# A change to a kernel

A Trainium2 kernel in raw Bass. Each change is traced through the code before it is run; then its result is given, and at the end why.

## The inputs

The reference program's inputs, by name, type and shape:

~~~text
x: float32 [4, 512, 512]
ctx_512: float32 [4, 512, 128]
mask_SxS2_bk1: bool [512, 512]
mask_BxS2_bf0: bool [4, 512]
g_xattn: float32 [1]
g_ffn: float32 [1]
L0_xattn_Wq: float32 [128, 128]
L0_xattn_bq: float32 [128]
L0_xattn_Wk: float32 [128, 128]
L0_xattn_bk: float32 [128]
L0_ffn_w_gate: float32 [2048, 512]
L0_ffn_w_up: float32 [2048, 512]
L0_ffn_w_down: float32 [512, 2048]
~~~

## The kernel

This version passes the check below. Parts that the changes do not touch are left out, as marked.

~~~python
from contextlib import ExitStack
import numpy as np
import concourse.bass as bass
from concourse import mybir
F32 = mybir.dt.float32
F16 = mybir.dt.float16
BF16 = mybir.dt.bfloat16
U8 = mybir.dt.uint8
ALU = mybir.AluOpType
ACT = mybir.ActivationFunctionType
AX = mybir.AxisListType
P = 128
B, S, D = 4, 512, 512
H = 128
I = 2048
TILES = S // P
T = B * TILES
KD = D // P
KI = I // P
NC = I // 512
CH = KD * 512
NH = 4
WARM = 8
EPS_LN = 1e-5
EPS_Q = 1e-5
QMAX = 127.0
LOW = 1536.0
ROUND = 1.5 * 2.0 ** 23
MAGIC = ROUND + float(0x6600)
MASKED = -1.5e35
NEG = -3.4028234663852886e38
SCALING = float(H) ** -0.5
GROUPS = [(0, 2), (2, 4), (4, 8), (8, 12), (12, 16)]
# ... lines 34 to 37 left out
def flamingo_block(nc, x, ctxT, attn_mask, pad_mask, gains, wqT, wkT, biases, w_gate, w_up, w_down, out):
    stack = ExitStack()
    with stack:
        def sb(name, shape, dt=F32):
            return stack.enter_context(nc.sbuf_tensor(name, shape, dt))
        def pb(name, shape, dt=F32):
            return stack.enter_context(nc.psum_tensor(name, shape, dt))
        def sem(name):
            return stack.enter_context(nc.semaphore(name))
# ... lines 47 to 63 left out
        nround_c = sb("nround_c", [P, 1])
# ... lines 65 to 105 left out
        inv2 = sb("inv2", [P, T])
        out_scale = sb("out_scale", [P, T])
        xqT = sb("xqT", [P, 2, TILES, KD, P], BF16)
        hid = sb("hid", [P, NH, I])
# ... lines 110 to 116 left out
        pA = pb("pA", [P, 512])
        pT16 = [p[:, :].bitcast(F16).rearrange("p (k t) -> p k t", t=P) for p in pT]
        pA16 = pA[:, :].bitcast(F16).rearrange("p (k t) -> p k t", t=P)
        first_banks = [pA, pT[0], pT[1], pU[0]]
# ... lines 121 to 144 left out
        down_k_done = sem("down_k_done")
        w_round_pool = sem("w_round_pool")
        w_round_dve = sem("w_round_dve")
        w_ready = sem("w_ready")
        q_done = sem("q_done")
        k_done = sem("k_done")
        q_ready = sem("q_ready")
# ... lines 152 to 158 left out
        scored = sem("scored")
# ... lines 160 to 186 left out
        xqT_ready = sem("xqT_ready")
# ... lines 188 to 194 left out
        inv2_ready = sem("inv2_ready")
        oscale_ready = sem("oscale_ready")
        hq_act = sem("hq_act")
        hq_dve = sem("hq_dve")
        hidT_done = sem("hidT_done")
        hidT_ready = sem("hidT_ready")
        down_half = sem("down_half")
        final_ready = sem("final_ready")
        HQ_BY = ["VA" if t < TILES or t % TILES == 1 or t == T - 1 else "AA" for t in range(T)]
        def hq_count(who, t, h):
            return "".join(HQ_BY)[:2 * t + h + 1].count(who)
        stages = [stage_a, stage_b, stage_a]
        ternary = [gate_w, up_w, down_w]
        w_dram = [w_gate, w_up, w_down]
        ABS_BY = ["AVAA", "AVAV", "AVAV"]
        ROUND_BY = ["VPVP", "PPPP", "PPPP"]
        def count(table, who, m, n):
            return "".join(table)[:NC * m + n + 1].count(who)
        block = stack.enter_context(nc.Block())
        @block.sync
        def _(sp):
            def load_x(g):
                t0, t1 = GROUPS[g]
                b, j0, j1 = t0 // TILES, t0 % TILES, (t1 - 1) % TILES + 1
                if b >= 2:
                    sp.wait_ge(w_ready, NC + b - 1)
                dst = x01[:, t0:t1, :] if b < 2 else x23[:, t0 - 2 * TILES:t1 - 2 * TILES, :]
                src = x[b, j0 * P:j1 * P, :].rearrange("(j p) d -> p j d", p=P)
                sp.dma_start(dst, src).then_inc(x_loaded[g], 16)
            def load_ctx(b):
                if b >= 2:
                    sp.wait_ge(k_done, b - 1)
                sp.dma_start(ctx_s[:, b % 2, :], ctxT[b]).then_inc(ctx_loaded[b], 16)
            def load_w(m, n):
                if m == 2:
                    sp.wait_ge(w_ready, n + 1)
                sp.dma_start(stages[m][:, n, :], w_dram[m][n]).then_inc(w_loaded[NC * m + n], 16)
            def store(t):
                sp.wait_ge(final_ready, t + 1)
                b, j = divmod(t, TILES)
                sp.dma_start(out[b, j * P:(j + 1) * P, :], xt(t)).then_inc(stored, 16)
            load_ctx(0)
            load_x(0)
            sp.dma_start(pad_u8, pad_mask.broadcast_to([P, B * S])).then_inc(mask_loaded, 16)
            sp.dma_start(attn_u8, attn_mask).then_inc(mask_loaded, 16)
            load_w(0, 0)
            load_w(0, 1)
# ... lines 242 to 254 left out
            for t in range(T):
                store(t)
            sp.wait_ge(stored, 16 * T)
        @block.gpsimd
        def _(pool):
            def pad_mask_bias(b0, b1):
                pool.tensor_scalar(pad_bias[:, b0:b1, :], pad_u8[:, b0 * S:b1 * S].rearrange("p (b t) -> p b t", t=S),
                                   MASKED, 1.0, ALU.mult, ALU.mult).then_inc(bias_made, 1)
            def attn_mask_bias(j0, j1):
                pool.tensor_scalar(attn_bias[:, j0:j1, :], attn_u8[:, j0 * S:j1 * S].rearrange("p (j t) -> p j t", t=S),
                                   MASKED, 1.0, ALU.mult, ALU.mult).then_inc(bias_made, 1)
            def mask(t):
                b, j = divmod(t, TILES)
                if t >= 2:
                    pool.wait_ge(masked, t - 1)
                pool.tensor_tensor(mask_bias[:, t % 2, :], attn_bias[:, j, :], pad_bias[:, b, :], ALU.add)\
                    .then_inc(mask_ready, 1)
            def rstd(g):
                t0, t1 = GROUPS[g]
                pool.wait_ge(stats1_done, t1)
                pool.tensor_scalar(ve1[:, t0:t1], mv1[:, t0:t1, 1], EPS_LN, 1.0, ALU.add, ALU.mult)\
                    .then_inc(ve1_done, 1)
                pool.wait_ge(ve1_done, g + 1)
                pool.tensor_tensor(rstd1[:, t0:t1], ve1[:, t0:t1], halves[:, 1:2].broadcast_to([P, t1 - t0]),
                                   ALU.pow).then_inc(rstd1_ready, 1)
            def residual1(t):
                probs_t = probs[:, t % TILES, :]
                pool.wait_ge(rgate_ready, group_of(t) + 1)
                pool.tensor_scalar(probs_t, probs_t, rgate[:, t:t + 1], 1.0, ALU.mult, ALU.mult).then_inc(gated, 1)
                pool.wait_ge(gated, t - TILES + 1)
                pool.tensor_tensor(xt(t), probs_t, xt(t), ALU.add).then_inc(x2_pool, 1)
            def std2(p):
                t0, t1 = pair(p)
                pool.wait_ge(stats2_done, t1)
                pool.tensor_scalar(ve2[:, t0:t1], mv2[:, t0:t1, 1], EPS_LN, 1.0, ALU.add, ALU.mult)\
                    .then_inc(ve2_done, 1)
                pool.wait_ge(ve2_done, p + 1)
                pool.tensor_tensor(sd2[:, t0:t1], ve2[:, t0:t1], halves[:, 0:1].broadcast_to([P, 2]),
                                   ALU.pow).then_inc(std2_ready, 1)
                pool.tensor_tensor(rs2[:, t0:t1], ve2[:, t0:t1], halves[:, 1:2].broadcast_to([P, 2]),
                                   ALU.pow).then_inc(std2_ready, 1)
            def centre(t):
                pool.wait_ge(stats2_done, t + 1)
                pool.tensor_scalar(probs[:, t % TILES, :], xt(t), mv2[:, t, 0:1], -1.0, ALU.subtract, ALU.mult)\
                    .then_inc(xm_pool, 1)
            def quantise_x(t):
                pool.wait_ge(ninv1_ready, t // 2 + 1)
                pool.wait_ge(xm_pool, t - TILES + 1)
                pool.tensor_scalar(probs[:, t % TILES, :], probs[:, t % TILES, :], ninv1[:, t:t + 1], MAGIC,
                                   ALU.mult, ALU.add).then_inc(xq_pool, 1)
            def gate_scales(p):
                t0, t1 = pair(p)
                pool.wait_ge(den1_done, p + 1)
                pool.wait_ge(std2_ready, 2 * p + 2)
                pool.tensor_tensor(xs[:, t0:t1], den1[:, t0:t1], rs2[:, t0:t1], ALU.mult).then_inc(xs_done, 1)
                if p == 0:
                    pool.wait_ge(ws127_done, 1)
                pool.wait_ge(xs_done, p + 1)
                pool.tensor_scalar(act_g[:, t0:t1], xs[:, t0:t1], ws127[:, 0:1], 1.0, ALU.mult, ALU.mult)\
                    .then_inc(act_g_ready, 1)
            def up_scales(p):
                t0, t1 = pair(p)
                if p == 0:
                    pool.wait_ge(ws127_done, 2)
                pool.tensor_scalar(act_u[:, t0:t1], xs[:, t0:t1], ws127[:, 1:2], 1.0, ALU.mult, ALU.mult)\
                    .then_inc(act_u_done, 1)
                pool.wait_ge(act_u_done, p + 1)
                pool.tensor_scalar(act_e[:, t0:t1], act_u[:, t0:t1], 1.0 / EPS_Q, 1.0, ALU.mult, ALU.mult)\
                    .then_inc(act_e_ready, 1)
            def weight_round(m, n):
                pool.wait_ge(winv_done, m + 1)
                pool.tensor_scalar(stages[m][:, n, :], stages[m][:, n, :], winv[:, m:m + 1], ROUND,
                                   ALU.mult, ALU.add).then_inc(w_round_pool, 1)
            def scale_out(t):
                if t == 0:
                    pool.wait_ge(down_k_done, 1)
                pool.wait_ge(den2_done, t + 1)
                pool.tensor_scalar(out_scale[:, t:t + 1], den2[:, t:t + 1], act_u[:, t:t + 1], down_k[:, :],
                                   ALU.mult, ALU.mult).then_inc(oscale_ready, 1)
            pool.memset(ones[:, :], 1.0).then_inc(consts, 1)
            pool.memset(round_c[:, :], ROUND).then_inc(consts, 1)
            pool.memset(nround_c[:, :], -ROUND).then_inc(consts, 1)
            pool.memset(magic_c[:, :], MAGIC).then_inc(consts, 1)
            pool.memset(halves[:, 0:1], 0.5).then_inc(consts, 1)
            pool.memset(halves[:, 1:2], -0.5).then_inc(consts, 1)
# ... lines 340 to 357 left out
            mask(3)
            rstd(1)
            std2(0)
            weight_round(0, 1)
            gate_scales(0)
            weight_round(0, 3)
            mask(4)
            mask(5)
            std2(1)
            gate_scales(1)
            for n in range(NC):
                weight_round(1, n)
            up_scales(0)
            up_scales(1)
            rstd(2)
            mask(6)
            mask(7)
            for n in range(NC):
                weight_round(2, n)
            scale_out(0)
            residual1(4)
            residual1(5)
            centre(4)
            centre(5)
            std2(2)
            residual1(6)
            residual1(7)
            scale_out(1)
            quantise_x(4)
            quantise_x(5)
            gate_scales(2)
            up_scales(2)
            centre(6)
            centre(7)
            std2(3)
            quantise_x(6)
            quantise_x(7)
            gate_scales(3)
            up_scales(3)
            scale_out(2)
            rstd(3)
            mask(8)
            mask(9)
            scale_out(3)
            for t in range(TILES, T):
                s, b = t % TILES, t // TILES
                a = TILES * (b + 1)
# ... lines 405 to 438 left out
        def _(act):
            def weight_abs(m, n):
                act.wait_ge(w_loaded[NC * m + n], 16)
                act.activation(ternary[m][:, n, :, :].rearrange("p k n -> p (k n)"), stages[m][:, n, :], ACT.Abs,
                               accum_out=abs_part[:, m, n:n + 1]).then_inc(abs_act, 1)
            def weight_sign(m, n):
                if ROUND_BY[m][n] == "P":
                    act.wait_ge(w_round_pool, count(ROUND_BY, "P", m, n))
                else:
                    act.wait_ge(w_round_dve, count(ROUND_BY, "V", m, n))
                act.activation(ternary[m][:, n, :, :].rearrange("p k n -> p (k n)"), stages[m][:, n, :], ACT.Sign,
                               bias=nround_c[:, :]).then_inc(w_ready, 1)
            def q_copy(b):
                act.wait_ge(q_done, b + 1)
                if b >= 2:
                    act.wait_ge(score_done, TILES * (b - 1))
                act.activation(qT[:, b % 2, :], pA[:, :], ACT.Identity, scale=SCALING, bias=bqs[:, :])\
                    .then_inc(q_ready, 1)
            def k_copy(b):
                act.wait_ge(k_done, b + 1)
                act.activation(kT[:, b % 2, :], pA[:, :], ACT.Identity, bias=bias_s[:, 1:2]).then_inc(k_ready, 1)
            def exp(t):
                act.wait_ge(negb_ready, group_of(t) + 1)
                act.activation(probs[:, t % TILES, :], probs[:, t % TILES, :], ACT.Exp, scale=rstd1[:, t:t + 1],
                               bias=negb[:, t:t + 1], accum_out=sums[:, t:t + 1]).then_inc(exp_done, 1)
            def centre(t):
                act.wait_ge(stats2_done, t + 1)
                act.activation(probs[:, t % TILES, :], xt(t), ACT.Identity, scale=-1.0,
                               bias=mv2[:, t, 0:1]).then_inc(xm_act, 1)
            def quantise_x(t):
                act.wait_ge(ninv1_ready, t // 2 + 1)
                act.activation(probs[:, t % TILES, :], probs[:, t % TILES, :], ACT.Identity,
                               scale=ninv1[:, t:t + 1], bias=magic_c[:, :]).then_inc(xq_act, 1)
            def silu(t, n):
                c = NC * t + n
                if n == 0:
                    if t % 2 == 0:
                        act.wait_ge(act_g_ready, t // 2 + 1)
                    if t >= NH:
                        act.wait_ge(hidT_done, 2 * (t - NH) + 2)
                    if t == NH - 1:
                        act.wait_ge(bias_made, 4)
                act.wait_ge(gate_done, c + 1)
                act.activation(hid[:, t % NH, n * 512:(n + 1) * 512], pG[n % 2][:, :], ACT.Silu,
                               scale=act_g[:, t:t + 1]).then_inc(silu_done, 1)
            def quantise_hidden(t, h):
                act.wait_ge(inv2_ready, t + 1)
                part = hid[:, t % NH, h * 1024:(h + 1) * 1024]
                act.activation(part, part, ACT.Identity, scale=inv2[:, t:t + 1], bias=magic_c[:, :])\
                    .then_inc(hq_act, 1)
            def copy_hiddenT(t, h):
                act.wait_ge(hidT_done, 2 * t + h + 1)
                if t:
                    act.wait_ge(down_half, 2 * (t - 1) + h + 1)
                act.activation(hidT[:, 8 * h:8 * h + 8, :], pT16[h], ACT.Copy, bias=-LOW).then_inc(hidT_ready, 1)
            act.dma_start(wq_s[:, :], wqT).then_inc(wq_loaded, 16)
            act.dma_start(bias_s[:, :], biases).then_inc(bias_loaded, 16)
# ... lines 496 to 500 left out
            q_copy(0)
            k_copy(0)
            weight_abs(0, 0)
            exp(0)
            exp(1)
            weight_abs(0, 2)
            centre(0)
            centre(1)
            weight_abs(0, 3)
            act.wait_ge(consts, 6)
            quantise_x(0)
            quantise_x(1)
            weight_sign(0, 0)
            exp(2)
            exp(3)
            weight_sign(0, 1)
            silu(0, 0)
            weight_sign(0, 2)
            silu(0, 1)
            weight_sign(0, 3)
            silu(0, 2)
            silu(0, 3)
            centre(2)
            centre(3)
            silu(1, 0)
            silu(1, 1)
            weight_abs(1, 0)
            silu(1, 2)
            silu(1, 3)
            quantise_x(2)
            quantise_x(3)
            weight_abs(1, 2)
            for n in range(NC):
                silu(2, n)
            q_copy(1)
            k_copy(1)
            for n in range(NC):
                weight_sign(1, n)
                silu(3, n)
            weight_abs(2, 0)
            weight_abs(2, 2)
            quantise_hidden(0, 1)
            quantise_hidden(1, 1)
            copy_hiddenT(0, 0)
            copy_hiddenT(0, 1)
            for n in range(NC):
                weight_sign(2, n)
            quantise_hidden(2, 1)
            copy_hiddenT(1, 0)
            for t in range(TILES, 2 * TILES):
                exp(t)
            copy_hiddenT(1, 1)
            q_copy(2)
            copy_hiddenT(2, 0)
            k_copy(2)
            quantise_hidden(3, 1)
            for t in range(TILES, T):
                s, b = t % TILES, t // TILES
                a = TILES * (b + 1)
# ... lines 560 to 562 left out
                if s == 3 and b + 2 < B:
                    q_copy(b + 2)
                silu(t, 1)
                if "A" == HQ_BY[t - 1][0]:
                    quantise_hidden(t - 1, 0)
                if s == 3 and b + 2 < B:
                    k_copy(b + 2)
# ... lines 570 to 582 left out
        def _(pe):
            def weight_sum(m):
                pe.wait_ge(abs_act, count(ABS_BY, "A", m, NC - 1))
                if "V" in ABS_BY[m]:
                    pe.wait_ge(abs_dve, count(ABS_BY, "V", m, NC - 1))
                if m:
                    pe.wait_ge(wsum_read, m)
                pe.matmul(pD[:, 0:NC], ones[:, :], abs_part[:, m, :], start=True, stop=True)\
                  .then_inc(wsum_done, 1)
            def project_q(b):
                pe.wait_ge(ctx_loaded[b], 16)
                pe.matmul(pA[:, :], wq_s[:, :], ctx_s[:, b % 2, :], start=True, stop=True).then_inc(q_done, 1)
            def project_k(b):
                pe.wait_ge(q_ready, b + 1)
                pe.matmul(pA[:, :], wk_s[:, :], ctx_s[:, b % 2, :], start=True, stop=True).then_inc(k_done, 1)
            def score(t, bank):
                b, j = divmod(t, TILES)
                pe.matmul(bank[:, :], qT[:, b % 2, j * P:(j + 1) * P], kT[:, b % 2, :], start=True, stop=True)\
                  .then_inc(score_done, 1)
            def transpose_x(p):
                if p < 2:
                    pe.wait_ge(xq_act, 2 * p + 2)
                else:
                    pe.wait_ge(xq_pool, 2 * p + 2 - TILES)
                for i in range(2):
                    halves16 = probs[:, (2 * p + i) % TILES, :].bitcast(F16)\
                        .rearrange("p (c two) -> p c two", two=2)
                    for k in range(KD):
                        ins = pe.transpose(pA16[:, KD * i + k, :], halves16[:, k * P:(k + 1) * P, 0], ident[:, :])
                ins.then_inc(xT_done, 1)
            def gate(t, n):
                c = NC * t + n
                if n == 0 and t % 2 == 0:
                    pe.wait_ge(xqT_ready, t // 2 + 1)
                if t == 0:
                    pe.wait_ge(w_ready, n + 1)
                if c >= 2:
                    pe.wait_ge(silu_done, c - 1)
                for k in range(KD):
# ... lines 622 to 624 left out
            def up(t, n):
                c = NC * t + n
                if t == 0:
                    pe.wait_ge(w_ready, NC + n + 1)
                if c >= 2:
                    pe.wait_ge(prod_done, c - 1)
                for k in range(KD):
                    ins = pe.matmul(pU[n % 2][:, :], xqT[:, t // TILES % 2, t % TILES, k, :], up_w[:, n, k, :],
                                    start=k == 0, stop=k == KD - 1)
                ins.then_inc(up_done, 1)
            def transpose_hidden(t, h):
                halves16 = hid[:, t % NH, :].bitcast(F16).rearrange("p (c two) -> p c two", two=2)
                if HQ_BY[t][h] == "A":
                    pe.wait_ge(hq_act, hq_count("A", t, h))
                else:
                    pe.wait_ge(hq_dve, hq_count("V", t, h))
                if t:
                    pe.wait_ge(hidT_ready, 2 * t + h - 1)
                for k in range(8):
                    c0 = (8 * h + k) * P
                    ins = pe.transpose(pT16[h][:, k, :], halves16[:, c0:c0 + P, 0], ident[:, :])
                ins.then_inc(hidT_done, 1)
            def down(t, quarter):
                if quarter == 0:
                    if t:
                        pe.wait_ge(final_ready, t)
                    else:
                        pe.wait_ge(w_ready, 3 * NC)
                if quarter % 2 == 0:
                    pe.wait_ge(hidT_ready, 2 * t + quarter // 2 + 1)
                for k in range(4 * quarter, 4 * quarter + 4):
                    ins = pe.matmul(pD[:, :], hidT[:, k, :], down_w[:, k // KD, k % KD, :],
                                    start=k == 0, stop=k == KI - 1)
                if quarter % 2 == 1:
                    ins.then_inc(down_half, 1)
# ... lines 660 to 669 left out
            pe.wait_ge(consts, 6)
            pe.wait_ge(ident_made, 3)
            pe.wait_ge(scored, 1)
            transpose_x(0)
            weight_sum(0)
            for n in range(NC):
                gate(0, n)
            for n in range(NC):
                gate(1, n)
            pe.wait_ge(xqT_ready, 1)
            transpose_x(1)
            weight_sum(1)
            for n in range(NC):
                gate(2, n)
            pe.wait_ge(xqT_ready, 2)
            project_q(1)
            project_k(1)
            for n in range(NC):
                if n == 0:
                    pe.wait_ge(scored, TILES)
                gate(3, n)
                up(0, n)
            weight_sum(2)
            pe.wait_ge(k_ready, 2)
            score(TILES, pA)
            for n in range(NC):
                up(1, n)
            pe.wait_ge(scored, TILES + 1)
            score(TILES + 1, pA)
            transpose_hidden(0, 0)
            transpose_hidden(0, 1)
            for n in range(NC):
                up(2, n)
            pe.wait_ge(scored, TILES + 2)
            score(TILES + 2, pA)
            for n in range(NC):
                up(3, n)
            pe.wait_ge(scored, TILES + 3)
            score(TILES + 3, pA)
            pe.wait_ge(wsum_read, 3)
            for q in range(4):
                down(0, q)
            transpose_hidden(1, 0)
            transpose_hidden(1, 1)
            for q in range(4):
                down(1, q)
            transpose_hidden(2, 0)
            pe.wait_ge(scored, 2 * TILES)
            project_q(2)
            transpose_hidden(2, 1)
            project_k(2)
            pe.wait_ge(k_ready, 3)
            transpose_x(2)
            pe.wait_ge(xqT_ready, 3)
            transpose_x(3)
            for t in range(TILES, T):
                s, b = t % TILES, t // TILES
# ... lines 727 to 747 left out
                if s == 0 and more:
                    pe.wait_ge(k_ready, b + 2)
                    pe.wait_ge(xqT_ready, 2 * b + (1 if b >= 2 else 2))
                    score(a, pA)
                if s == 1 and more:
                    pe.wait_ge(scored, a + 2)
                    score(a + 2, pA)
                if s == 3 and b + 2 < B:
                    pe.wait_ge(scored, a + TILES)
                    project_q(b + 2)
                down(t - 2, 0)
                gate(t, 1)
                up(t, 1)
                if s == 0 and b >= 2:
                    if more:
                        pe.wait_ge(scored, a + 1)
                    transpose_x(t // 2 + 1)
                if s == 3 and b + 2 < B:
# ... lines 766 to 769 left out
                if s == 0 and more:
                    pe.wait_ge(scored, a + 1)
                    pe.wait_ge(xqT_ready, 2 * b + 2)
                    score(a + 1, pA)
                if s == 1 and more:
# ... lines 775 to 795 left out
        def _(dve):
            def stats1(t0, t1):
                dve.wait_ge(x_loaded[group_of(t0)], 16)
                for t in range(t0, t1):
                    dve.bn_stats(st1[:, t, :], xt(t)).then_inc(stats1_part, 1)
                for t in range(t0, t1):
                    dve.wait_ge(stats1_part, t + 1)
                    dve.bn_aggr(mv1[:, t, :], st1[:, t, :]).then_inc(stats1_done, 1)
            def score(t, bank):
                dve.wait_ge(score_done, t + 1)
                dve.wait_ge(stats1_done, t + 1)
                if t >= TILES:
                    dve.wait_ge(xT_done, (t - TILES) // 2 + 1)
                dve.scalar_tensor_tensor(probs[:, t % TILES, :], xt(t), mv1[:, t, 0:1], bank[:, :],
                                         ALU.subtract, ALU.mult).then_inc(scored, 1)
                dve.wait_ge(scored, t + 1)
                dve.wait_ge(mask_ready, t + 1)
                dve.tensor_tensor_reduce(probs[:, t % TILES, :], probs[:, t % TILES, :], mask_bias[:, t % 2, :],
                                         1.0, NEG, ALU.add, ALU.max, mx[:, t:t + 1]).then_inc(masked, 1)
            def exp_bias(g):
                t0, t1 = GROUPS[g]
                dve.wait_ge(masked, t1)
                dve.wait_ge(rstd1_ready, g + 1)
                dve.scalar_tensor_tensor(negb[:, t0:t1], mx[:, t0:t1], -1.0, rstd1[:, t0:t1], ALU.mult, ALU.mult)\
                   .then_inc(negb_ready, 1)
            def gate_sums(g):
                t0, t1 = GROUPS[g]
                dve.wait_ge(exp_done, t1)
                dve.scalar_tensor_tensor(ssum[:, t0:t1], mx[:, t0:t1], MASKED / 2, sums[:, t0:t1],
                                         ALU.is_gt, ALU.mult).then_inc(ssum_done, 1)
                dve.wait_ge(ssum_done, g + 1)
                dve.reciprocal(rsum[:, t0:t1], ssum[:, t0:t1]).then_inc(rsum_done, 1)
                dve.wait_ge(rsum_done, g + 1)
                dve.tensor_scalar(rgate[:, t0:t1], rsum[:, t0:t1], tanh_g[:, 0:1], None, ALU.mult)\
                   .then_inc(rgate_ready, 1)
            def residual1(t):
                dve.wait_ge(rgate_ready, group_of(t) + 1)
                dve.scalar_tensor_tensor(xt(t), probs[:, t % TILES, :], rgate[:, t:t + 1], xt(t),
                                         ALU.mult, ALU.add).then_inc(x2_dve, 1)
            def stats2(t):
                if t < TILES:
                    dve.wait_ge(x2_dve, t + 1)
                else:
                    dve.wait_ge(x2_pool, t - TILES + 1)
                dve.bn_stats(st2[:, t, :], xt(t)).then_inc(stats2_part, 1)
                dve.wait_ge(stats2_part, t + 1)
                dve.bn_aggr(mv2[:, t, :], st2[:, t, :]).then_inc(stats2_done, 1)
            def absmax_x(t):
                if t < TILES:
                    dve.wait_ge(xm_act, t + 1)
                else:
                    dve.wait_ge(xm_pool, t - TILES + 1)
                dve.tensor_reduce(am1[:, t:t + 1], probs[:, t % TILES, :], AX.X, ALU.max, apply_absolute_value=True)\
                   .then_inc(am1_done, 1)
            def inverse_x(p):
                t0, t1 = pair(p)
                dve.wait_ge(am1_done, t1)
                dve.wait_ge(std2_ready, 2 * p + 1)
                dve.scalar_tensor_tensor(den1[:, t0:t1], sd2[:, t0:t1], QMAX * EPS_Q, am1[:, t0:t1],
                                         ALU.mult, ALU.add).then_inc(den1_done, 1)
                dve.wait_ge(den1_done, p + 1)
                dve.reciprocal(rec1[:, t0:t1], den1[:, t0:t1]).then_inc(rec1_done, 1)
                dve.wait_ge(rec1_done, p + 1)
                dve.tensor_scalar(ninv1[:, t0:t1], rec1[:, t0:t1], -QMAX, None, ALU.mult).then_inc(ninv1_ready, 1)
            def reciprocal_scale(p):
                t0, t1 = pair(p)
                dve.wait_ge(act_e_ready, p + 1)
                dve.reciprocal(rec_e[:, t0:t1], act_e[:, t0:t1]).then_inc(rec_e_done, 1)
            def copy_xT(p):
                b = p // 2
                dve.wait_ge(xT_done, p + 1)
                if b >= 2:
                    dve.wait_ge(up_done, NC * (TILES * (b - 2) + 2 * (p % 2) + 2))
                dve.tensor_scalar(xqT[:, b % 2, 2 * (p % 2):2 * (p % 2) + 2, :, :].rearrange("p j k t -> p (j k) t"),
                                  pA16, -LOW, None, ALU.add).then_inc(xqT_ready, 1)
            def product(t, n):
                c = NC * t + n
                dve.wait_ge(up_done, c + 1)
                dve.wait_ge(silu_done, c + 1)
                part = hid[:, t % NH, n * 512:(n + 1) * 512]
                dve.tensor_tensor(part, pU[n % 2][:, :], part, ALU.mult).then_inc(prod_done, 1)
            def absmax_hidden(t, h):
                dve.wait_ge(prod_done, NC * t + 2 * h + 2)
                dve.tensor_reduce(am2[:, t, h:h + 1], hid[:, t % NH, h * 1024:(h + 1) * 1024], AX.X, ALU.max,
                                  apply_absolute_value=True).then_inc(am2_part, 1)
            def inverse_hidden(t):
                dve.wait_ge(am2_part, 2 * t + 2)
                dve.tensor_tensor(am2m[:, t:t + 1], am2[:, t, 0:1], am2[:, t, 1:2], ALU.max).then_inc(am2_done, 1)
                dve.wait_ge(am2_done, t + 1)
                dve.wait_ge(rec_e_done, t // 2 + 1)
                dve.scalar_tensor_tensor(den2[:, t:t + 1], am2m[:, t:t + 1], 1.0 / QMAX, rec_e[:, t:t + 1],
                                         ALU.mult, ALU.add).then_inc(den2_done, 1)
                dve.wait_ge(den2_done, t + 1)
                dve.reciprocal(inv2[:, t:t + 1], den2[:, t:t + 1]).then_inc(inv2_ready, 1)
            def quantise_hidden(t, h):
                dve.wait_ge(inv2_ready, t + 1)
                part = hid[:, t % NH, h * 1024:(h + 1) * 1024]
                dve.tensor_scalar(part, part, inv2[:, t:t + 1], MAGIC, ALU.mult, ALU.add).then_inc(hq_dve, 1)
            def residual2(t):
                dve.wait_ge(down_half, 2 * t + 2)
                dve.wait_ge(oscale_ready, t + 1)
                dve.scalar_tensor_tensor(xt(t), pD[:, :], out_scale[:, t:t + 1], xt(t), ALU.mult, ALU.add)\
                   .then_inc(final_ready, 1)
            def weight_abs(m, n):
                dve.wait_ge(w_loaded[NC * m + n], 16)
                dve.tensor_reduce(abs_part[:, m, n:n + 1], stages[m][:, n, :], AX.X, ALU.add,
                                  apply_absolute_value=True).then_inc(abs_dve, 1)
            def weight_scale(m):
                dve.wait_ge(wsum_done, m + 1)
                dve.tensor_reduce(wsum[:, m:m + 1], pD[:, 0:NC], AX.X, ALU.add).then_inc(wsum_read, 1)
                dve.wait_ge(wsum_read, m + 1)
                dve.tensor_scalar(wscale[:, m:m + 1], wsum[:, m:m + 1], 1.0 / (D * I), EPS_Q, ALU.mult, ALU.add)\
# ... lines 908 to 913 left out
                else:
                    dve.tensor_scalar(down_k[:, :], wscale[:, 2:3], tanh_g[:, 1:2], None, ALU.mult)\
                       .then_inc(down_k_done, 1)
            def weight_round(m, n):
                dve.wait_ge(winv_done, m + 1)
                dve.tensor_scalar(stages[m][:, n, :], stages[m][:, n, :], winv[:, m:m + 1], ROUND,
                                  ALU.mult, ALU.add).then_inc(w_round_dve, 1)
            dve.wait_ge(bias_loaded, 16)
            dve.tensor_scalar(bqs[:, :], bias_s[:, 0:1], SCALING, None, ALU.mult).then_inc(bqs_done, 1)
            stats1(0, 2)
            score(0, first_banks[0])
            score(1, first_banks[1])
            exp_bias(0)
            stats1(2, 4)
            weight_abs(0, 1)
            dve.wait_ge(tanh_done, 1)
            gate_sums(0)
            residual1(0)
            residual1(1)
            stats2(0)
            stats2(1)
            score(2, first_banks[2])
            absmax_x(0)
            absmax_x(1)
            inverse_x(0)
            score(3, first_banks[3])
            exp_bias(1)
            weight_scale(0)
            weight_round(0, 0)
            copy_xT(0)
            weight_round(0, 2)
            gate_sums(1)
            residual1(2)
            residual1(3)
            stats2(2)
            stats2(3)
            weight_abs(1, 1)
            absmax_x(2)
            absmax_x(3)
            inverse_x(1)
            weight_abs(1, 3)
            copy_xT(1)
            weight_scale(1)
            stats1(4, 8)
            reciprocal_scale(0)
            reciprocal_scale(1)
            for n in range(NC):
                product(0, n)
                if n == 1:
                    absmax_hidden(0, 0)
            absmax_hidden(0, 1)
            inverse_hidden(0)
            quantise_hidden(0, 0)
            weight_abs(2, 1)
            weight_abs(2, 3)
            score(4, pA)
            for n in range(NC):
                product(1, n)
                if n == 1:
                    absmax_hidden(1, 0)
            absmax_hidden(1, 1)
            inverse_hidden(1)
            quantise_hidden(1, 0)
            weight_scale(2)
            score(5, pA)
            for n in range(NC):
                product(2, n)
                if n == 1:
                    absmax_hidden(2, 0)
            absmax_hidden(2, 1)
            inverse_hidden(2)
            quantise_hidden(2, 0)
            score(6, pA)
            for n in range(NC):
                product(3, n)
                if n == 1:
                    absmax_hidden(3, 0)
            absmax_hidden(3, 1)
            inverse_hidden(3)
            quantise_hidden(3, 0)
            score(7, pA)
            exp_bias(2)
            residual2(0)
            gate_sums(2)
            stats2(4)
            stats2(5)
            residual2(1)
# ... lines 1001 to 1013 left out
            for t in range(TILES, T):
# ... lines 1015 to 1019 left out
                if t > TILES:
                    residual2(t - 3)
                product(t, 0)
                if "V" == HQ_BY[t - 1][0] and t > TILES:
                    quantise_hidden(t - 1, 0)
                if more:
                    if s == 0:
# ... lines 1027 to 1067 left out
_TRANSPOSED = ("ctx_512", "L0_xattn_Wq", "L0_xattn_Wk", "L0_ffn_w_gate", "L0_ffn_w_up", "L0_ffn_w_down")
# ... lines 1069 to 1080 left out
_INS = ["x", "ctx_512", "mask_SxS2_bk1", "mask_BxS2_bf0", "gains", "L0_xattn_Wq", "L0_xattn_Wk", "biases",
        "L0_ffn_w_gate", "L0_ffn_w_up", "L0_ffn_w_down"]
def kernel(**inputs):
# ... lines 1084 to 1088 left out
    for name in _INS:
        a = np.ascontiguousarray(laid[name])
        arrays[f"in_{name}"] = a
        args.append(nc.dram_tensor(f"in_{name}", a.shape, mybir.dt.from_np(a.dtype), kind="ExternalInput").ap())
    out = nc.dram_tensor("out", (B, S, D), F32, kind="ExternalOutput").ap()
# ... lines 1094 to 1097 left out
~~~

## The check

Each version is built for the chip and then run in the instruction-level simulator with its race detector on. The run must end, and the outputs must be finite and agree with the reference within bounds. A version can fail by a data race, a semaphore race, a deadlock, NaN or inf, wrong values, a read of memory that it has not written, or a refusal by the build. The simulator fills memory that was never written with NaN and refuses most reads of bytes that still belong to an earlier tile.

## Change 1, to the kernel above

~~~diff
--- before.py
+++ after.py
@@ -145,7 +145,9 @@
         down_k_done = sem("down_k_done")
         w_round_pool = sem("w_round_pool")
         w_round_dve = sem("w_round_dve")
-        w_ready = sem("w_ready")
+        w_upper = sem("w_upper")
+        w_ready_act = sem("w_ready_act")
+        w_ready_dve = sem("w_ready_dve")
         q_done = sem("q_done")
         k_done = sem("k_done")
         q_ready = sem("q_ready")
@@ -196,18 +198,25 @@
         oscale_ready = sem("oscale_ready")
         hq_act = sem("hq_act")
         hq_dve = sem("hq_dve")
+        hq_pool = sem("hq_pool")
         hidT_done = sem("hidT_done")
         hidT_ready = sem("hidT_ready")
         down_half = sem("down_half")
         final_ready = sem("final_ready")
-        HQ_BY = ["VA" if t < TILES or t % TILES == 1 or t == T - 1 else "AA" for t in range(T)]
+        HQ_BY = ["AP" if t < TILES else "VA" if t % TILES == 1 or t == T - 1 else "AA" for t in range(T)]
         def hq_count(who, t, h):
             return "".join(HQ_BY)[:2 * t + h + 1].count(who)
         stages = [stage_a, stage_b, stage_a]
         ternary = [gate_w, up_w, down_w]
         w_dram = [w_gate, w_up, w_down]
-        ABS_BY = ["AVAA", "AVAV", "AVAV"]
-        ROUND_BY = ["VPVP", "PPPP", "PPPP"]
+        ABS_BY = ["AAAA", "AVAA", "AAAA"]
+        ROUND_BY = ["PPPV", "PVPP", "PPPP"]
+        SIGN_BY = ["VAVA", "VVAA", "AAAA"]
+        def wait_ternary(engine, m, n):
+            if SIGN_BY[m][n] == "A":
+                engine.wait_ge(w_ready_act, count(SIGN_BY, "A", m, n))
+            else:
+                engine.wait_ge(w_ready_dve, count(SIGN_BY, "V", m, n))
         def count(table, who, m, n):
             return "".join(table)[:NC * m + n + 1].count(who)
         block = stack.enter_context(nc.Block())
@@ -217,7 +226,7 @@
                 t0, t1 = GROUPS[g]
                 b, j0, j1 = t0 // TILES, t0 % TILES, (t1 - 1) % TILES + 1
                 if b >= 2:
-                    sp.wait_ge(w_ready, NC + b - 1)
+                    wait_ternary(sp, 1, b - 2)
                 dst = x01[:, t0:t1, :] if b < 2 else x23[:, t0 - 2 * TILES:t1 - 2 * TILES, :]
                 src = x[b, j0 * P:j1 * P, :].rearrange("(j p) d -> p j d", p=P)
                 sp.dma_start(dst, src).then_inc(x_loaded[g], 16)
@@ -227,7 +236,7 @@
                 sp.dma_start(ctx_s[:, b % 2, :], ctxT[b]).then_inc(ctx_loaded[b], 16)
             def load_w(m, n):
                 if m == 2:
-                    sp.wait_ge(w_ready, n + 1)
+                    wait_ternary(sp, 0, n)
                 sp.dma_start(stages[m][:, n, :], w_dram[m][n]).then_inc(w_loaded[NC * m + n], 16)
             def store(t):
                 sp.wait_ge(final_ready, t + 1)
@@ -331,6 +340,10 @@
                 pool.wait_ge(den2_done, t + 1)
                 pool.tensor_scalar(out_scale[:, t:t + 1], den2[:, t:t + 1], act_u[:, t:t + 1], down_k[:, :],
                                    ALU.mult, ALU.mult).then_inc(oscale_ready, 1)
+            def quantise_hidden(t, h):
+                pool.wait_ge(inv2_ready, t + 1)
+                part = hid[:, t % NH, h * 1024:(h + 1) * 1024]
+                pool.tensor_scalar(part, part, inv2[:, t:t + 1], MAGIC, ALU.mult, ALU.add).then_inc(hq_pool, 1)
             pool.memset(ones[:, :], 1.0).then_inc(consts, 1)
             pool.memset(round_c[:, :], ROUND).then_inc(consts, 1)
             pool.memset(nround_c[:, :], -ROUND).then_inc(consts, 1)
@@ -358,31 +371,37 @@
             mask(3)
             rstd(1)
             std2(0)
+            weight_round(0, 0)
             weight_round(0, 1)
             gate_scales(0)
-            weight_round(0, 3)
+            weight_round(0, 2)
             mask(4)
             mask(5)
             std2(1)
+            weight_round(1, 0)
+            weight_round(1, 2)
+            weight_round(1, 3)
             gate_scales(1)
-            for n in range(NC):
-                weight_round(1, n)
             up_scales(0)
             up_scales(1)
             rstd(2)
             mask(6)
-            mask(7)
             for n in range(NC):
                 weight_round(2, n)
+            mask(7)
             scale_out(0)
+            quantise_hidden(0, 1)
+            scale_out(1)
+            quantise_hidden(1, 1)
             residual1(4)
             residual1(5)
+            scale_out(2)
+            quantise_hidden(2, 1)
             centre(4)
             centre(5)
             std2(2)
             residual1(6)
             residual1(7)
-            scale_out(1)
             quantise_x(4)
             quantise_x(5)
             gate_scales(2)
@@ -390,15 +409,15 @@
             centre(6)
             centre(7)
             std2(3)
+            scale_out(3)
+            quantise_hidden(3, 1)
             quantise_x(6)
             quantise_x(7)
             gate_scales(3)
             up_scales(3)
-            scale_out(2)
             rstd(3)
             mask(8)
             mask(9)
-            scale_out(3)
             for t in range(TILES, T):
                 s, b = t % TILES, t // TILES
                 a = TILES * (b + 1)
@@ -447,7 +466,7 @@
                 else:
                     act.wait_ge(w_round_dve, count(ROUND_BY, "V", m, n))
                 act.activation(ternary[m][:, n, :, :].rearrange("p k n -> p (k n)"), stages[m][:, n, :], ACT.Sign,
-                               bias=nround_c[:, :]).then_inc(w_ready, 1)
+                               bias=nround_c[:, :]).then_inc(w_ready_act, 1)
             def q_copy(b):
                 act.wait_ge(q_done, b + 1)
                 if b >= 2:
@@ -501,59 +520,61 @@
             q_copy(0)
             k_copy(0)
             weight_abs(0, 0)
+            weight_abs(0, 1)
             exp(0)
             exp(1)
             weight_abs(0, 2)
+            weight_abs(0, 3)
             centre(0)
             centre(1)
-            weight_abs(0, 3)
+            exp(2)
+            exp(3)
             act.wait_ge(consts, 6)
+            weight_abs(1, 0)
             quantise_x(0)
             quantise_x(1)
-            weight_sign(0, 0)
-            exp(2)
-            exp(3)
             weight_sign(0, 1)
+            weight_abs(1, 2)
+            weight_abs(1, 3)
             silu(0, 0)
-            weight_sign(0, 2)
             silu(0, 1)
             weight_sign(0, 3)
+            centre(2)
+            centre(3)
             silu(0, 2)
             silu(0, 3)
-            centre(2)
-            centre(3)
+            quantise_x(2)
+            quantise_x(3)
+            weight_sign(1, 2)
             silu(1, 0)
             silu(1, 1)
-            weight_abs(1, 0)
+            weight_abs(2, 0)
             silu(1, 2)
             silu(1, 3)
-            quantise_x(2)
-            quantise_x(3)
-            weight_abs(1, 2)
+            weight_abs(2, 1)
+            weight_sign(1, 3)
+            q_copy(1)
+            weight_abs(2, 2)
+            k_copy(1)
+            weight_abs(2, 3)
             for n in range(NC):
                 silu(2, n)
-            q_copy(1)
-            k_copy(1)
+            quantise_hidden(0, 0)
             for n in range(NC):
-                weight_sign(1, n)
                 silu(3, n)
-            weight_abs(2, 0)
-            weight_abs(2, 2)
-            quantise_hidden(0, 1)
-            quantise_hidden(1, 1)
+                weight_sign(2, n)
             copy_hiddenT(0, 0)
             copy_hiddenT(0, 1)
-            for n in range(NC):
-                weight_sign(2, n)
-            quantise_hidden(2, 1)
+            quantise_hidden(1, 0)
             copy_hiddenT(1, 0)
+            copy_hiddenT(1, 1)
             for t in range(TILES, 2 * TILES):
                 exp(t)
-            copy_hiddenT(1, 1)
+            quantise_hidden(2, 0)
             q_copy(2)
             copy_hiddenT(2, 0)
             k_copy(2)
-            quantise_hidden(3, 1)
+            quantise_hidden(3, 0)
             for t in range(TILES, T):
                 s, b = t % TILES, t // TILES
                 a = TILES * (b + 1)
@@ -563,7 +584,7 @@
                 if s == 3 and b + 2 < B:
                     q_copy(b + 2)
                 silu(t, 1)
-                if "A" == HQ_BY[t - 1][0]:
+                if t > TILES and HQ_BY[t - 1][0] == "A":
                     quantise_hidden(t - 1, 0)
                 if s == 3 and b + 2 < B:
                     k_copy(b + 2)
@@ -615,7 +636,7 @@
                 if n == 0 and t % 2 == 0:
                     pe.wait_ge(xqT_ready, t // 2 + 1)
                 if t == 0:
-                    pe.wait_ge(w_ready, n + 1)
+                    wait_ternary(pe, 0, n)
                 if c >= 2:
                     pe.wait_ge(silu_done, c - 1)
                 for k in range(KD):
@@ -625,7 +646,7 @@
             def up(t, n):
                 c = NC * t + n
                 if t == 0:
-                    pe.wait_ge(w_ready, NC + n + 1)
+                    wait_ternary(pe, 1, n)
                 if c >= 2:
                     pe.wait_ge(prod_done, c - 1)
                 for k in range(KD):
@@ -636,8 +657,10 @@
                 halves16 = hid[:, t % NH, :].bitcast(F16).rearrange("p (c two) -> p c two", two=2)
                 if HQ_BY[t][h] == "A":
                     pe.wait_ge(hq_act, hq_count("A", t, h))
+                elif HQ_BY[t][h] == "V":
+                    pe.wait_ge(hq_dve, hq_count("V", t, h))
                 else:
-                    pe.wait_ge(hq_dve, hq_count("V", t, h))
+                    pe.wait_ge(hq_pool, hq_count("P", t, h))
                 if t:
                     pe.wait_ge(hidT_ready, 2 * t + h - 1)
                 for k in range(8):
@@ -645,11 +668,10 @@
                     ins = pe.transpose(pT16[h][:, k, :], halves16[:, c0:c0 + P, 0], ident[:, :])
                 ins.then_inc(hidT_done, 1)
             def down(t, quarter):
-                if quarter == 0:
-                    if t:
-                        pe.wait_ge(final_ready, t)
-                    else:
-                        pe.wait_ge(w_ready, 3 * NC)
+                if t == 0:
+                    wait_ternary(pe, 2, quarter)
+                elif quarter == 0:
+                    pe.wait_ge(final_ready, t)
                 if quarter % 2 == 0:
                     pe.wait_ge(hidT_ready, 2 * t + quarter // 2 + 1)
                 for k in range(4 * quarter, 4 * quarter + 4):
@@ -670,56 +692,70 @@
             pe.wait_ge(consts, 6)
             pe.wait_ge(ident_made, 3)
             pe.wait_ge(scored, 1)
+            weight_sum(0)
             transpose_x(0)
-            weight_sum(0)
-            for n in range(NC):
-                gate(0, n)
+            gate(0, 0)
+            gate(0, 1)
+            weight_sum(1)
+            gate(0, 2)
+            gate(0, 3)
+            pe.wait_ge(xqT_ready, 1)
+            transpose_x(1)
             for n in range(NC):
                 gate(1, n)
-            pe.wait_ge(xqT_ready, 1)
-            transpose_x(1)
-            weight_sum(1)
-            for n in range(NC):
-                gate(2, n)
+                up(0, n)
             pe.wait_ge(xqT_ready, 2)
             project_q(1)
+            gate(2, 0)
+            up(1, 0)
             project_k(1)
-            for n in range(NC):
-                if n == 0:
-                    pe.wait_ge(scored, TILES)
-                gate(3, n)
-                up(0, n)
+            gate(2, 1)
+            up(1, 1)
             weight_sum(2)
             pe.wait_ge(k_ready, 2)
-            score(TILES, pA)
-            for n in range(NC):
-                up(1, n)
-            pe.wait_ge(scored, TILES + 1)
-            score(TILES + 1, pA)
+            score(4, pA)
+            gate(2, 2)
+            up(1, 2)
+            gate(2, 3)
+            up(1, 3)
+            pe.wait_ge(scored, 5)
+            score(5, pA)
+            gate(3, 0)
+            up(2, 0)
             transpose_hidden(0, 0)
+            gate(3, 1)
+            up(2, 1)
+            pe.wait_ge(scored, 6)
+            score(6, pA)
             transpose_hidden(0, 1)
-            for n in range(NC):
-                up(2, n)
-            pe.wait_ge(scored, TILES + 2)
-            score(TILES + 2, pA)
-            for n in range(NC):
-                up(3, n)
-            pe.wait_ge(scored, TILES + 3)
-            score(TILES + 3, pA)
+            gate(3, 2)
+            up(2, 2)
+            gate(3, 3)
+            up(2, 3)
+            pe.wait_ge(scored, 7)
+            score(7, pA)
+            up(3, 0)
+            up(3, 1)
+            transpose_hidden(1, 0)
             pe.wait_ge(wsum_read, 3)
-            for q in range(4):
-                down(0, q)
-            transpose_hidden(1, 0)
+            down(0, 0)
+            down(0, 1)
+            up(3, 2)
+            down(0, 2)
             transpose_hidden(1, 1)
-            for q in range(4):
-                down(1, q)
-            transpose_hidden(2, 0)
+            down(0, 3)
+            up(3, 3)
             pe.wait_ge(scored, 2 * TILES)
             project_q(2)
-            transpose_hidden(2, 1)
+            down(1, 0)
+            down(1, 1)
             project_k(2)
+            transpose_hidden(2, 0)
+            down(1, 2)
+            down(1, 3)
             pe.wait_ge(k_ready, 3)
             transpose_x(2)
+            transpose_hidden(2, 1)
             pe.wait_ge(xqT_ready, 3)
             transpose_x(3)
             for t in range(TILES, T):
@@ -918,6 +954,15 @@
                 dve.wait_ge(winv_done, m + 1)
                 dve.tensor_scalar(stages[m][:, n, :], stages[m][:, n, :], winv[:, m:m + 1], ROUND,
                                   ALU.mult, ALU.add).then_inc(w_round_dve, 1)
+            def weight_ternary(m, n):
+                chunk = ternary[m][:, n, :, :].rearrange("p k n -> p (k n)")
+                if ROUND_BY[m][n] == "P":
+                    dve.wait_ge(w_round_pool, count(ROUND_BY, "P", m, n))
+                else:
+                    dve.wait_ge(w_round_dve, count(ROUND_BY, "V", m, n))
+                dve.tensor_scalar(chunk, stages[m][:, n, :], ROUND, 1.0, ALU.subtract, ALU.min).then_inc(w_upper, 1)
+                dve.wait_ge(w_upper, count(SIGN_BY, "V", m, n))
+                dve.tensor_scalar(chunk, chunk, -1.0, None, ALU.max).then_inc(w_ready_dve, 1)
             dve.wait_ge(bias_loaded, 16)
             dve.tensor_scalar(bqs[:, :], bias_s[:, 0:1], SCALING, None, ALU.mult).then_inc(bqs_done, 1)
             stats1(0, 2)
@@ -925,76 +970,76 @@
             score(1, first_banks[1])
             exp_bias(0)
             stats1(2, 4)
-            weight_abs(0, 1)
+            score(2, first_banks[2])
             dve.wait_ge(tanh_done, 1)
             gate_sums(0)
             residual1(0)
             residual1(1)
             stats2(0)
             stats2(1)
-            score(2, first_banks[2])
+            score(3, first_banks[3])
+            exp_bias(1)
             absmax_x(0)
             absmax_x(1)
             inverse_x(0)
-            score(3, first_banks[3])
-            exp_bias(1)
             weight_scale(0)
-            weight_round(0, 0)
+            weight_round(0, 3)
+            weight_ternary(0, 0)
+            gate_sums(1)
             copy_xT(0)
-            weight_round(0, 2)
-            gate_sums(1)
             residual1(2)
             residual1(3)
             stats2(2)
             stats2(3)
             weight_abs(1, 1)
+            weight_ternary(0, 2)
+            weight_scale(1)
             absmax_x(2)
             absmax_x(3)
             inverse_x(1)
-            weight_abs(1, 3)
+            weight_round(1, 1)
+            weight_ternary(1, 0)
+            weight_ternary(1, 1)
             copy_xT(1)
-            weight_scale(1)
             stats1(4, 8)
             reciprocal_scale(0)
             reciprocal_scale(1)
-            for n in range(NC):
-                product(0, n)
-                if n == 1:
-                    absmax_hidden(0, 0)
+            product(0, 0)
+            product(0, 1)
+            absmax_hidden(0, 0)
+            product(0, 2)
+            product(0, 3)
             absmax_hidden(0, 1)
             inverse_hidden(0)
-            quantise_hidden(0, 0)
-            weight_abs(2, 1)
-            weight_abs(2, 3)
+            product(1, 0)
+            product(1, 1)
+            weight_scale(2)
+            absmax_hidden(1, 0)
             score(4, pA)
-            for n in range(NC):
-                product(1, n)
-                if n == 1:
-                    absmax_hidden(1, 0)
+            product(1, 2)
+            product(1, 3)
             absmax_hidden(1, 1)
             inverse_hidden(1)
-            quantise_hidden(1, 0)
-            weight_scale(2)
             score(5, pA)
-            for n in range(NC):
-                product(2, n)
-                if n == 1:
-                    absmax_hidden(2, 0)
+            product(2, 0)
+            product(2, 1)
+            absmax_hidden(2, 0)
+            score(6, pA)
+            product(2, 2)
+            product(2, 3)
             absmax_hidden(2, 1)
             inverse_hidden(2)
-            quantise_hidden(2, 0)
-            score(6, pA)
-            for n in range(NC):
-                product(3, n)
-                if n == 1:
-                    absmax_hidden(3, 0)
+            score(7, pA)
+            exp_bias(2)
+            product(3, 0)
+            product(3, 1)
+            absmax_hidden(3, 0)
+            product(3, 2)
+            gate_sums(2)
+            residual2(0)
+            product(3, 3)
             absmax_hidden(3, 1)
             inverse_hidden(3)
-            quantise_hidden(3, 0)
-            score(7, pA)
-            exp_bias(2)
-            residual2(0)
-            gate_sums(2)
             stats2(4)
             stats2(5)
             residual2(1)
@@ -1020,7 +1065,7 @@
                 if t > TILES:
                     residual2(t - 3)
                 product(t, 0)
-                if "V" == HQ_BY[t - 1][0] and t > TILES:
+                if t > TILES and HQ_BY[t - 1][0] == "V":
                     quantise_hidden(t - 1, 0)
                 if more:
                     if s == 0:
~~~

### Trace

1. Hunks in order.
 - `w_ready` becomes `w_ready_act` and `w_ready_dve`; `w_upper` and `hq_pool` are new.
 - `HQ_BY` for t<4 becomes "AP". `ABS_BY`, `ROUND_BY` change; `SIGN_BY` and `wait_ternary` are new.
 - SP: `load_x`, `load_w` waits on the ternary chunks (stage_a, stage_b, x23).
 - Pool: new `quantise_hidden`; rounds, `mask(7)` and `scale_out` reordered.
 - ACT: sign increments `w_ready_act`; abs, exp, sign, silu, quantise reordered; loop guard `t > TILES`.
 - PE: waits in `gate`, `up`, `transpose_hidden`, `down`; prologue interleaved; `wait_ge(scored, TILES)` removed (pU[0]).
 - DVE: new `weight_ternary`; prologue reordered; loop guard rewritten.

2. Do the table counts match issue order? Pool rounds (0,0),(0,1),(0,2),(1,0),(1,2),(1,3),(2,0..3), giving `w_round_pool` 1..10; "PPPV","PVPP","PPPP" counts 1,2,3,4,5,6,7..10. DVE rounds (0,3),(1,1), counts 1,2. ACT signs (0,1),(0,3),(1,2),(1,3),(2,0..3), counts 1..8. DVE ternaries (0,0),(0,2),(1,0),(1,1), counts 1..4, the same for `w_upper`. Abs on ACT: 4, then 7, then 11; DVE abs (1,1) is 1. `weight_sum` waits exactly 4, 7 with 1, and 11. Each semaphore has one incrementing engine. `count` is defined after `wait_ternary` but before any call. All match.

3. Is `weight_ternary` the same value as the sign? The stage holds ROUND plus an integer. `ROUND, 1.0, ALU.subtract, ALU.min` gives that integer capped at 1, `-1.0 ... ALU.max` floors it at -1. Result is -1, 0 or 1, as Sign gives. The intermediate in BF16 is an integer capped at 1; a negative one large enough to round still ends at -1. SBUF operands and immediates are legal on VectorE.
 The second operation reads what the first wrote on the same engine. The Trainium skill's VectorE page says the drain does not make that safe; `dve.wait_ge(w_upper, count(...))` supplies the wait. Chunk scratch written earlier by ACT Abs is ordered through abs_act, `wsum_done` and DVE's `weight_scale`.

4. Can SP overwrite a stage still read? `load_w(2, n)` waits for ternary (0,n): stage_a[n] is last read by the sign or by the first DVE operation, which completed before the second issued. `load_x` for b=2,3 waits ternary (1,0),(1,1), i.e. `w_ready_dve` 3 and 4. The old values NC+1 and NC+2 named the same chunks. Closed.
 SP lines 242 to 254 are left out. ACT now runs `weight_abs(2, 0)` and `(2, 1)` before `q_copy(1)`. A `load_ctx(3)`, waiting k_done 2, ahead of `load_w(2, 0)` or `load_w(2, 1)` would turn this into a cycle; no printed line shows such an order.

5. Removed `wait_ge(scored, TILES)`: does `up(0, 0)` overwrite pU[0] while `score(3, first_banks[3])` reads it? `up(0, 0)` waits ternary (1,0), `w_ready_dve >= 3`. DVE issues `weight_ternary(1, 0)` after `score(3)`, which itself executed `dve.wait_ge(scored, t + 1)` with value 4. Thus the bank read completed before the increment. Ordered. pT[0] and pT[1] are written only after PE has waited scored 5.

6. First phase, for a cycle. DVE score(2), score(3) need masks 2 and 3; `mask(3)` waits masked 2. `exp_bias(1)` gets rstd(1) from stats1_done 4. ACT exp(2), exp(3) then run. ACT abs(0,0..3) precede centre(0), so `weight_sum(0)` may precede `transpose_x(0)`. `weight_scale(0)` releases Pool rounds (0,0),(0,1). Pool `gate_scales(0)` has den1_done 1 and ws127 before round (0,2), which DVE `weight_ternary(0, 2)` needs.
 PE `weight_sum(1)` after gate(0,1) needs abs_act 7: abs (1,3) precedes silu(0,0). It needs abs_dve 1, which is after stats2(3) and depends on nothing later in PE. `gate(0, 2)` needs w_ready_dve 2, available before `weight_scale(1)`. `transpose_x(1)` needs xq_act 4; ACT reaches it after silu(0,3), and gate(0,3) is earlier on PE.

7. Middle phase. up(0,0) needs DVE past `inverse_x(1)`, fed by centre(2), centre(3) and std2(1), all available. up(0,3) needs w_ready_act 4: ACT passes silu(1,3) and abs(2,1) first; gate(1,3) is issued before up(0,3). gate(2,0) needs silu_done 7, up(1,0) prod_done 3. `project_k(1)` needs q_ready 2, after sign(1,3). `weight_sum(2)` needs abs_act 11: abs(2,3) follows `k_copy(1)`, whose project is earlier. DVE meets `weight_scale(2)` after product(1,1), whose up(1,1) is before `weight_sum(2)`.
 score(4) raises masked to 5, freeing Pool `mask(6)`; rounds (2,n) follow, then `mask(7)` at masked 6 after DVE score(5). up(1,3) needs prod_done 6; gate(3,0) silu_done 11; up(2,0) prod_done 7. All come earlier.

8. Hidden transposes. `transpose_hidden(0, 0)` waits hq_act 1, after silu(2,3), already fed by gate(2,3). `(0, 1)` waits hq_pool 1: Pool passes mask(7), scale_out(0), quantise. It needs no score beyond 5, while PE has already issued score(6). score(7) in DVE needs mask_ready 8, also reached.
 `(1, 0)` waits hq_act 2, after both copies of tile 0. `(1, 1)` waits hq_pool 2, placed before `residual1(4)`, so Pool does not yet need exp_done 8. The exps follow `copy_hiddenT(1, 1)`, needing down_half 2 from `down(0, 3)`, which PE issues before up(3,3). DVE `gate_sums(2)` sits before product(3,3), but up(3,3) needs only prod_done 14. No cycle.

9. Last part of the prologue. `down(1, 0)` needs final_ready 1: residual2(0) needs down_half 2 and oscale_ready 1. project_q(2) is after scored 8, project_k(2) after q_ready 3. `copy_hiddenT(2, 0)` needs hidT_done 5 and down_half 3; both precede PE's k_ready 3 wait. Pool's `quantise_hidden(2, 1)` precedes centre(4), whose stats2(4) follows inverse_hidden(3). `transpose_hidden(2, 1)` waits hq_pool 3. `scale_out(3)` needs den2_done 4, already made. Closed.

10. Memory in the moved quantisation. Pool reads and writes hid half 1 after inv2_ready t+1, which follows both absmax reads; ACT has half 0, disjoint. The slot is reused by `silu(t >= NH)` only after hidT_done 2*(t-NH)+2, past the transpose that waited hq_pool. The Pool operand form matches `quantise_x`, SBUF only. No Pool-to-Pool read is new: act_u is covered by the act_u_done wait.
 Counts later: A is 4 before the loop, (4,0) is 5; V restarts at 1 for t=5. The guard stops a second `quantise_hidden(3, 0)`. The unseen loop lines for half 1 still see letter "A" wherever they did, except t-1=3, which is now "P"; there the old kernel already issued (3,1) before the loop, so it must have been skipped at t=4.

11. Does interleaving disturb accumulation? down uses pD, up uses pU, gate uses pG; each group's start clears only its own bank, per the Trainium skill's PSUM page. `down(0, q)` waits chunk q through w_ready_act 5..8, and pD was released by `wsum_read` 3. down_w is written by abs(2,n) earlier than before; no printed line gives it another user. Closed as far as printed.

12. No fault was found. The riskiest access is `up(0, 0)` into pU[0] with its scored wait gone, closed by `wait_ternary(pe, 1, n)` on `w_ready_dve` 3 behind DVE's own scored 4 wait. What remains is the unseen SP load order and aliases. The forecast is a pass.

Verdict before the run: it passes the check (chance of passing: 86 in 100).

### Result

The version passed the check.

## Why change 1 passed

A near version failed with a data race:

~~~text
RaceCondition: Single-core race (core 0)
READ(hid) without proper synchronization with prior op WRITE(hid) which is Activation instruction #71, but this READ is only synchronized with Activation instructions through #70.
Prior Instruction I-612 : ACT Activation wait:S[inv2_ready]>=4 out=[dt.float32@hid_set+6144:[[8192, 128], [1, 1024]]] in=[dt.float32@hid_set+6144:[[8192, 128], [1, 1024]], dt.float32@magic_c_set:[[1, 128], [1, 1]], dt.float32@inv2_set+3:[[16, 128], [1, 1]], 0] func=ActivationFunctionType.Identity  update:S[hq_act]++1
[cut]
~~~

From that version to this one:

~~~diff
--- before.py
+++ after.py
@@ -585,5 +585,5 @@
                     q_copy(b + 2)
                 silu(t, 1)
-                if "A" == HQ_BY[t - 1][0]:
+                if t > TILES and HQ_BY[t - 1][0] == "A":
                     quantise_hidden(t - 1, 0)
                 if s == 3 and b + 2 < B:
@@ -1066,5 +1066,5 @@
                     residual2(t - 3)
                 product(t, 0)
-                if "V" == HQ_BY[t - 1][0] and t > TILES:
+                if t > TILES and HQ_BY[t - 1][0] == "V":
                     quantise_hidden(t - 1, 0)
                 if more:
~~~

The easiest place to break is the first trip of ACT's steady loop. The change sets `HQ_BY` to "AP" for t < TILES, and ACT's prologue now issues `quantise_hidden(3, 0)`. At t = 4 the loop reads `HQ_BY[3][0]`, which is "A". The guard `if t > TILES and HQ_BY[t - 1][0] == "A":` skips the call.

Without it, ACT multiplies slot 3, half 0 by `inv2` a second time and adds `MAGIC` again. `hq_act` reaches 4 at the first pass, and that is all `transpose_hidden(3, 0)` waits for. The near version's message fits: `hid_set+6144` is 3 × 2048, the span is 1024 elements, the scale is `inv2_set+3`, and the update is `hq_act`. The unnamed reader is ACT's own repeated `quantise_hidden(3, 0)`, which reads the half in place, and #71 is the first write. The rule comes from the code and the message: a second in-place pass on the same engine reads what the first wrote, and needs a wait or an explicit drain between them.

In the earlier passing kernel the unguarded ACT test was harmless, since `HQ_BY[3]` was "VA". The DVE edit only swaps two operands of `and`, so it is inert. The remaining order rests on exact counts, such as `w_ready_dve` 3 before `up(0, 0)`.

On a chip. No chip run of this version is shown, and a pass in the simulator leaves that open.

The trace in hindsight. The forecast was right. Step 10 decided it: "The guard stops a second `quantise_hidden(3, 0)`", with the A count 4 before the loop and (4,0) at 5. Step 12 ranked the `pU[0]` access as riskiest, though the near version broke at the guard. Step 4 left the SP load order open and step 11 left the aliases of `down_w` open; the pass settles both for the simulator only. Step 10's account of half 1 at t = 4 was inferred from left-out loop lines, and step 6 took the `ws127` increment from lines not printed.

To carry over. When a per-tile engine table changes and the prologue already handles the last prologue tile, evaluate every loop test that indexes t - 1 at the first trip, and check that the tile is quantised only once and the semaphore count still names that write.
